# A change to a kernel

A Trainium2 kernel in Tile for eight cores. Each change is traced through the code before it is run; then its result is given, and at the end why.

## The inputs

From the reference program:

~~~python
kernel_name = 'mk_recurrent_d1_jaxref_r8_216fce'
_drawn_inputs = setup_float32
def setup_float32(seed: int=0):
    np.random.seed(seed)
    _w = jnp.asarray
    def _L0_attn_setup():
        import jax, jax.numpy as jnp
        import numpy as np
        B, T, C, H = (2, 256, 256, 16)
        HD = C // H
        BASE = 10000.0
        def _rope_tables(seq_len, d):
            p = jnp.arange(d // 2, dtype=jnp.float32)
            theta = jnp.power(BASE, -2.0 ** p / d)
            pos = jnp.arange(1, seq_len + 1, dtype=jnp.float32)[:, None]
            c = pos * theta
            ang = jnp.concatenate([c, c], axis=-1)
            return (jnp.cos(ang), jnp.sin(ang))
        def _rope(x):
            d = x.shape[-1]
            cos, sin = _rope_tables(x.shape[-2], d)
            half = d // 2
            x_rot = jnp.concatenate([-x[..., half:], x[..., :half]], axis=-1)
            return x * cos + x_rot * sin
        key = jax.random.key(0)
        k1, k2, k3 = jax.random.split(key, 3)
        x = jax.random.normal(k1, (B, T, C), dtype=jnp.float32)
        Wqkv = jax.random.normal(k2, (3 * C, C), dtype=jnp.float32) * 0.02
        bqkv = jnp.zeros((3 * C,), dtype=jnp.float32)
        Wo = jax.random.normal(k3, (C, C), dtype=jnp.float32) * 0.02
        bo = jnp.zeros((C,), dtype=jnp.float32)
        return {'x': x, 'Wqkv': Wqkv, 'bqkv': bqkv, 'Wo': Wo, 'bo': bo}
    _L0_attn_in = _L0_attn_setup()
    def _L0_ffn_setup():
        import math
        import jax, jax.numpy as jnp
        import numpy as np
        DIM = 256
        RANK = 8
        B, T = (4, 512)
        def _orthogonal(key, n):
            a = jax.random.normal(key, (n, n), dtype=jnp.float32)
            q, r = jnp.linalg.qr(a)
            q = q * jnp.sign(jnp.diagonal(r))[None, :]
            return q
        key = jax.random.key(0)
        kx, kf = jax.random.split(key)
        x = jax.random.normal(kx, (B, T, DIM), dtype=jnp.float32)
        fkeys = jax.random.split(kf, RANK)
        factors = jnp.stack([_orthogonal(fkeys[r], DIM) * (r + 1) ** (-0.5) for r in range(RANK)])
        bias = jnp.zeros((DIM,), dtype=jnp.float32)
        return {'x': x, 'factors': factors, 'bias': bias}
    _L0_ffn_in = _L0_ffn_setup()
    _d = {'L0_attn_x': _L0_attn_in['x'], 'L0_attn_Wqkv': _L0_attn_in['Wqkv'], 'L0_attn_bqkv': _L0_attn_in['bqkv'], 'L0_attn_Wo': _L0_attn_in['Wo'], 'L0_attn_bo': _L0_attn_in['bo'], 'L0_ffn_factors': _L0_ffn_in['factors'], 'L0_ffn_bias': _L0_ffn_in['bias']}
    _x0 = _d['L0_attn_x']
    _d['L0_attn_x'] = jax.random.normal(jax.random.fold_in(jax.random.key(0), 1), (4, 512, 256), dtype=_x0.dtype)
    del _x0
    return _d
def setup_float32(seed=0):
    import zlib
    import numpy as np
    out = dict(_drawn_inputs(seed))
    spreads = {'L0_attn_bqkv': (0.0, 0.754), 'L0_attn_bo': (0.0, 0.397), 'L0_ffn_bias': (0.0, 0.8)}
    factors = {'L0_attn_Wqkv': 8.0, 'L0_attn_Wo': 4.974}
    for name, (base, spread) in spreads.items():
        noise = np.random.default_rng([zlib.crc32(name.encode()), seed]).standard_normal(out[name].shape)
        drawn = base * np.exp(spread * noise) if base else spread * noise
        out[name] = jnp.asarray(drawn.astype(out[name].dtype))
    for name, factor in factors.items():
        out[name] = (out[name] * factor).astype(out[name].dtype)
    return out
def setup_inputs():
    return {k: jnp.asarray(v).astype(jnp.bfloat16) for k, v in setup_float32(0).items()}
~~~

## The kernel

This version passes the check below. Lines that stand in the diff are not repeated here, as marked.

~~~python
import numpy as np
import ml_dtypes
import concourse.bass as bass
from concourse import mybir
from concourse.libnrt import PhysicalAddress, get_dma_mask_from_physical, logical_to_physical_core_id
F32 = mybir.dt.float32
BF = mybir.dt.bfloat16
F16 = mybir.dt.float16
AF = mybir.ActivationFunctionType
OP = mybir.AluOpType
AX = mybir.AxisListType
PSUM = bass.MemoryType.PSUM
POOL = mybir.EngineType.Pool
MROW = 22
def input_shard_spec():
    return {"L0_attn_x": (("core_a", "core_b"), None, None)}
def _consts():
    ident = np.eye(128)
    sel = np.zeros((128, 256))
    for h in range(8):
        base = (h // 4) * 128 + (h % 4) * 32
        for e in range(16):
            sel[h * 16 + e, base + e] = 1.0
        for d in range(8):
            sel[h * 16 + d + 8, base + 16 + d] = -1.0
            sel[h * 16 + d, base + 16 + d + 8] = 1.0
    for j in range(8):
        sel[:, 32 * j + MROW] = 0.0
    dup = np.zeros((128, 128))
    for a in range(128):
        for b in range(128):
            if a // 32 == b // 32 and a % 16 == b % 16 and a % 32 != MROW and b % 32 != MROW:
# ... lines 33 to 39 stand in the diff
    c = (pos * theta).astype(np.float32)
    ang = np.concatenate([c, c], axis=-1).astype(np.float64)
    tab = np.zeros((128, 512))
    for j in range(4):
# ... lines 44 to 57 stand in the diff
    here = int(arm) % 128
    return (PhysicalAddress.from_phys(phys, node_id=arm.node_id_4), get_dma_mask_from_physical(here, phys),
            bin(get_dma_mask_from_physical(phys, here)).count("1"))
def kernel(tc, ins, outs):
    nc = tc.nc
    x = ins["L0_attn_x"]
    wqkv, bqkv = ins["L0_attn_Wqkv"], ins["L0_attn_bqkv"]
# ... lines 65 to 213 stand in the diff
                    nc.tensor.matmul(hps[:, tp], lhs.rearrange("p q o -> p (q o)"), fsum[:, cc], start=(cc == 0), stop=False)
                nc.tensor.matmul(hps[:, tp], ones[:], fbr[:], start=False, stop=True)
            nc.scalar.activation(th[:], hps[:], AF.Tanh, scale=0.5)
# ... lines 217 to 320 stand in the diff
~~~

## The check

Each version is built for the chip and then run in the instruction-level simulator with its race detector on. The run must end, and the outputs must be finite and agree with the reference within bounds. A version can fail by a data race, a semaphore race, a deadlock, NaN or inf, wrong values, a read of memory that it has not written, or a refusal by the build. The simulator fills memory that was never written with NaN and refuses most reads of bytes that still belong to an earlier tile. Tile gives a tile its slot at its first write; tiles of one tag take their slots in the order in which the code first writes them, while other ready work may be reordered; a deadlock over slots is found when the kernel is built.

## Change 1, to the kernel above

~~~diff
--- before.py
+++ after.py
@@ -33,7 +33,9 @@
                 dup[a, b] = 0.25
     q = np.arange(128)
     mask = np.where(q[None, :] > q[:, None], -1.0e30, 0.0)
-    main = np.concatenate([ident, sel, dup, mask], axis=1).astype(ml_dtypes.bfloat16)
+    neg = np.zeros((128, 4))
+    neg[MROW::32, 2:] = -1.0
+    main = np.concatenate([ident, sel, dup, mask, neg], axis=1).astype(ml_dtypes.bfloat16)
     p = np.arange(8, dtype=np.float32)
     theta = np.power(np.float32(10000.0), (-(np.float32(2.0) ** p) / np.float32(16))).astype(np.float32)
     pos = np.arange(1, 513, dtype=np.float32)[:, None]
@@ -44,14 +46,12 @@
         tab[32 * j:32 * j + 16] = np.cos(ang).T
         tab[32 * j + 16:32 * j + 32] = np.sin(ang).T
         tab[32 * j + MROW] = 1.0
-    cv = np.zeros((128, 4), dtype=np.float32)
-    cv[MROW::32, 2:] = -1.0
     perm = np.zeros((2, 128, 128))
     for par in range(2):
         for i in range(64):
             perm[par, 2 * i + par, i] = 1.0
             perm[par, 2 * i + 1 - par, 64 + i] = 1.0
-    return main, tab.astype(np.float16), cv, perm.astype(ml_dtypes.bfloat16)
+    return main, tab.astype(np.float16), perm.astype(ml_dtypes.bfloat16)
 def _peer(arm, r):
     base = arm.logical - arm.logical % 8
     phys = logical_to_physical_core_id(base + r, arm.node_id_4)
@@ -65,149 +65,143 @@
     wo, bo = ins["L0_attn_Wo"], ins["L0_attn_bo"]
     fac, fb = ins["L0_ffn_factors"], ins["L0_ffn_bias"]
     out = outs[0]
-    main_np, tab_np, cv_np, perm_np = _consts()
+    main_np, tab_np, perm_np = _consts()
     main_d = nc.inline_tensor(main_np, name="c_main")
     tab_d = nc.inline_tensor(tab_np, name="c_tab")
-    cv_d = nc.inline_tensor(cv_np, name="c_cv")
     perm_d = nc.inline_tensor(perm_np, name="c_perm")
     hp_g = nc.gpsimd.partition_id() % 2
     hp_t = nc.tensor.partition_id() % 2
     with tc.tile_pool(name="sb", bufs=1) as sb, \
-            tc.tile_pool(name="mm", bufs=3, space=PSUM) as pmm, \
-            tc.tile_pool(name="py", bufs=1, space=PSUM) as py, \
-            tc.tile_pool(name="pms", bufs=1, space=PSUM) as pms:
-        nc.scalar.preload_act_table(AF.Sqrt)
+            tc.tile_pool(name="p1", bufs=2, space=PSUM) as pp1, \
+            tc.tile_pool(name="p2", bufs=3, space=PSUM) as pp2, \
+            tc.tile_pool(name="pym", bufs=1, space=PSUM) as pym:
         xr = sb.tile([128, 4, 256], BF, name="xr")
+        cm = sb.tile([128, 644], BF, name="cm")
+        wr = sb.tile([128, 6, 256], BF, name="wr")
+        bcol = sb.tile([128, 6], BF, name="bcol")
+        tab = sb.tile([128, 512], F16, name="tab")
+        fr = sb.tile([128, 2, 8, 256], BF, name="fr")
+        wor = sb.tile([128, 2, 256], BF, name="wor")
+        fbr = sb.tile([1, 256], BF, name="fbr")
+        bor = sb.tile([1, 256], BF, name="bor")
+        perm = sb.tile([128, 128], BF, name="perm")
+        xq = sb.tile([128, 2, 256], BF, name="xq")
         xv = x.rearrange("one (t p) c -> p (one t) c", p=128)
         nc.sync.dma_start(out=xr[:, 0:2], in_=xv[:, 0:2])
-        cm = sb.tile([128, 640], BF, name="cm")
         nc.scalar.dma_start(out=cm[:], in_=main_d[:, :])
         nc.sync.dma_start(out=xr[:, 2:4], in_=xv[:, 2:4])
-        wr = sb.tile([128, 6, 256], BF, name="wr")
+        nc.scalar.dma_start(out=bcol[:], in_=bqkv.rearrange("(r p) -> p r", p=128), allow_slow_non_contiguous=True)
         nc.sync.dma_start(out=wr[:], in_=wqkv.rearrange("(r p) c -> p r c", p=128))
-        cv = sb.tile([128, 4], F32, name="cv")
-        nc.scalar.dma_start(out=cv[:], in_=cv_d[:, :])
-        bcol = sb.tile([128, 6], BF, name="bcol")
-        nc.scalar.dma_start(out=bcol[:], in_=bqkv.rearrange("(r p) -> p r", p=128), allow_slow_non_contiguous=True)
-        tab = sb.tile([128, 512], F16, name="tab")
-        nc.sync.dma_start(out=tab[:], in_=tab_d[:, :])
-        fr = sb.tile([128, 2, 8, 256], BF, name="fr")
-        for cc in range(2):
-            nc.sync.dma_start(out=fr[:, cc], in_=fac.rearrange("r (cc p) e -> cc p r e", p=128)[cc])
-        wor = sb.tile([128, 2, 256], BF, name="wor")
+        nc.scalar.dma_start(out=tab[:], in_=tab_d[:, :])
+        fv = fac.rearrange("r (cc p) e -> p cc r e", p=128)
+        for k in range(2):
+            for cc in range(2):
+                nc.sync.dma_start(out=fr[:, cc, 4 * k:4 * k + 4], in_=fv[:, cc, 4 * k:4 * k + 4])
         nc.sync.dma_start(out=wor[:], in_=wo.rearrange("(r p) c -> p r c", p=128))
-        fbr = sb.tile([1, 256], BF, name="fbr")
-        nc.scalar.dma_start(out=fbr[:], in_=fb[:].unsqueeze(0))
-        bor = sb.tile([1, 256], BF, name="bor")
-        nc.scalar.dma_start(out=bor[:], in_=bo[:].unsqueeze(0))
+        nc.gpsimd.dma_start(out=perm[:], in_=perm_d[bass.ds(hp_g, 1), :, :].rearrange("o p c -> p (o c)"))
+        for t2 in range(2):
+            nc.gpsimd.dma_start(
+                out=xq[64 * t2:64 * t2 + 64],
+                in_=x.rearrange("one (tp t2 q hh) c -> t2 q (one tp) hh c", tp=2, t2=2, hh=2)[t2][:, :, bass.ds(hp_g, 1), :].rearrange("q a o c -> q a (o c)"))
+        nc.gpsimd.dma_start(out=fbr[:], in_=fb[:].unsqueeze(0))
+        nc.gpsimd.dma_start(out=bor[:], in_=bo[:].unsqueeze(0))
         ident = cm[:, 0:128]
         sel = cm[:, 128:384]
         dup = cm[:, 384:512]
         mask = cm[:, 512:640]
+        neg = cm[:, 640:644]
+        ones = sb.tile([1, 128], BF, name="ones")
+        half = sb.tile([1, 128], BF, name="half")
+        mxp = [[sb.tile([128, 128], BF, name=f"mxp{t}{g}") for g in range(2)] for t in range(4)]
+        vt = sb.tile([128, 4, 8, 17], BF, name="vt")
+        maskw = sb.tile([128, 512], BF, name="maskw")
         eps = sb.tile([128, 1], F32, name="eps")
-        nc.vector.memset(eps[:], 1e-5)
-        ones = sb.tile([1, 128], BF, name="ones")
-        nc.gpsimd.memset(ones[:], 1.0)
-        half = sb.tile([1, 128], BF, name="half")
-        nc.gpsimd.memset(half[:], 0.5)
-        mxp = [[sb.tile([128, 128], BF, name=f"mxp{t}{g}") for g in range(2)] for t in range(4)]
-        for t in range(4):
+        gat = {1: sb.tile([128, 8, 256], BF, name="gat1"), 3: sb.tile([128, 8, 256], BF, name="gat3"), 0: sb.tile([128, 8, 256], BF, name="gat0")}
+        yr = {1: sb.tile([128, 64], BF, name="yr1"), 3: sb.tile([128, 128], BF, name="yr3"), 0: sb.tile([128, 64], BF, name="yr0")}
+        yt = {1: sb.tile([128, 2, 64], BF, name="yt1"), 3: sb.tile([128, 2, 128], BF, name="yt3"), 0: sb.tile([128, 2, 64], BF, name="yt0")}
+        nc.gpsimd.memset(maskw[:, 0:384], 0.0)
+        nc.gpsimd.tensor_copy(maskw[:, 384:512], mask)
+        nc.gpsimd.memset(vt[:, :, :, 16:17], 1.0)
+        for t in (1, 2, 3, 0):
             for g in range(2):
                 nc.gpsimd.memset(mxp[t][g][:], 0.0)
-        vt = sb.tile([128, 4, 8, 17], BF, name="vt")
-        nc.gpsimd.memset(vt[:, :, :, 16:17], 1.0)
-        gat = [sb.tile([128, 8, 256], BF, name=f"gat{t}") for t in range(4)]
-        for t in range(4):
-            nc.gpsimd.memset(gat[t][:], 0.0)
-        yr = [sb.tile([128, 64], BF, name=f"yr{t}") for t in range(4)]
-        perm = sb.tile([128, 128], BF, name="perm")
-        nc.gpsimd.dma_start(out=perm[:], in_=perm_d[bass.ds(hp_g, 1), :, :].rearrange("o p c -> p (o c)"))
-        xq = sb.tile([128, 2, 256], BF, name="xq")
-        for t2 in range(2):
-            nc.gpsimd.dma_start(
-                out=xq[64 * t2:64 * t2 + 64],
-                in_=x.rearrange("one (tp t2 q hh) c -> t2 q (one tp) hh c", tp=2, t2=2, hh=2)[t2][:, :, bass.ds(hp_g, 1), :].rearrange("q a o c -> q a (o c)"))
+        nc.gpsimd.memset(ones[:], 1.0)
+        nc.gpsimd.memset(half[:], 0.5)
+        for k in (1, 3, 0):
+            nc.gpsimd.memset(gat[k][:].bitcast(F32), 0.0)
         def wrow(s, cc):
             return wr[:, bass.ds(hp_t + 2 * s, 1), cc * 128:(cc + 1) * 128].rearrange("p o c -> p (o c)")
         wqk = sb.tile([128, 2, 2, 256], BF, name="wqk")
-        ps = pmm.tile([128, 2, 512], F32, tag="mm", name="ps")
-        for which in range(2):
-            for cc in range(2):
-                nc.tensor.matmul(ps[:, which, cc * 256:(cc + 1) * 256], wrow(which, cc), sel, start=True, stop=True)
-        nc.scalar.copy(wqk[:, 0].rearrange("p a b -> p (a b)"), ps[:, 0])
-        nc.vector.tensor_copy(wqk[:, 1].rearrange("p a b -> p (a b)"), ps[:, 1])
         wv = sb.tile([128, 2, 128], BF, name="wv")
         wot = sb.tile([128, 2, 256], BF, name="wot")
-        ps = pms.tile([128, 2, 128], BF, tag="ms", name="ps")
-        for cc in range(2):
-            nc.tensor.transpose(ps[:, cc], wrow(2, cc), ident)
-        nc.scalar.copy(wv[:], ps[:])
-        bps = pms.tile([128, 4], F32, tag="ms", name="bps")
-        for s in range(2):
-            for g in range(2):
-                nc.tensor.matmul(bps[:, 2 * s + g:2 * s + g + 1], sel[:, g * 128:(g + 1) * 128],
-                                 bcol[:, bass.ds(hp_t + 2 * s, 1)], start=True, stop=True)
         bpos = sb.tile([128, 4], F32, name="bpos")
-        nc.vector.tensor_tensor(bpos[:], bps[:], cv[:], OP.add)
         xn = sb.tile([128, 4, 256], BF, name="xn")
         st = sb.tile([128, 4, 6], F32, name="st")
         mv = sb.tile([128, 4, 2], F32, name="mv")
         rs = sb.tile([128, 4], F32, name="rs")
         xnt = sb.tile([128, 2, 512], BF, name="xnt")
-        for hf in range(2):
+        qs = sb.tile([128, 2, 512], BF, name="qs")
+        ks = sb.tile([128, 2, 512], BF, name="ks")
+        qd = sb.tile([128, 2, 512], BF, name="qd")
+        fsum = sb.tile([128, 2, 256], BF, name="fsum")
+        th = sb.tile([128, 2, 256], F32, name="th")
+        hh = sb.tile([128, 2, 256], F32, name="hh")
+        g2t = sb.tile([128, 2, 256], F32, name="g2t")
+        xg = sb.tile([128, 2, 256], F32, name="xg")
+        cb = sb.tile([128, 256], F32, name="cb")
+        junk = sb.tile([128, 512], BF, name="junk")
+        ym = pym.tile([128, 512], F32, name="ym")
+        fps = ym[:].rearrange("p (a b) -> p a b", a=2)
+        qp2 = ym[:, 136:392]
+        def stat(t):
+            nc.vector.bn_stats(st[:, t], xr[:, t])
+        def aggr(t):
+            nc.vector.bn_aggr(mv[:, t], st[:, t])
+        def rstd(hf):
             hs = slice(2 * hf, 2 * hf + 2)
-            for t in (2 * hf, 2 * hf + 1):
-                nc.vector.bn_stats(st[:, t], xr[:, t])
-                nc.vector.bn_aggr(mv[:, t], st[:, t])
             nc.scalar.activation(rs[:, hs], mv[:, hs, 1], AF.Sqrt, bias=eps[:])
             nc.vector.reciprocal(rs[:, hs], rs[:, hs])
-            for t in (2 * hf, 2 * hf + 1):
-                nc.vector.tensor_scalar(xn[:, t], xr[:, t], mv[:, t, 0:1], rs[:, t:t + 1], OP.subtract, OP.mult)
-            xp = pmm.tile([128, 2, 256], BF, tag="mm", name="xp")
+        def norm(t):
+            nc.vector.tensor_scalar(xn[:, t], xr[:, t], mv[:, t, 0:1], rs[:, t:t + 1], OP.subtract, OP.mult)
+        def xtr(hf):
+            xp = pp2.tile([128, 2, 256], BF, tag="s2", name="xp")
             for t in range(2):
                 for cc in range(2):
                     nc.tensor.transpose(xp[:, cc, t * 128:(t + 1) * 128], xn[:, 2 * hf + t, cc * 128:(cc + 1) * 128], ident)
             nc.scalar.copy(xnt[:, :, 256 * hf:256 * hf + 256], xp[:])
-        nc.scalar.preload_act_table(AF.Exp)
-        qs = sb.tile([128, 2, 512], BF, name="qs")
-        ks = sb.tile([128, 2, 512], BF, name="ks")
-        qd = sb.tile([128, 2, 512], BF, name="qd")
-        for hf in range(2):
+        def proj(s, hf):
             c = slice(256 * hf, 256 * hf + 256)
-            for s, dst in ((0, qs), (1, ks)):
-                pp = pmm.tile([128, 2, 512], F32, tag="mm", name="pp")
-                for g in range(2):
-                    for cc in range(2):
-                        nc.tensor.matmul(pp[:, g, 0:256], wqk[:, s, cc, g * 128:(g + 1) * 128], xnt[:, cc, c],
-                                         start=(cc == 0), stop=(cc == 1))
-                    nc.vector.scalar_tensor_tensor(dst[:, g, c], pp[:, g, 0:256], bpos[:, 2 * s + g:2 * s + g + 1], tab[:, c], OP.add, OP.mult)
-            qdp = pms.tile([128, 2, 256], F32, tag="ms", name="qdp")
+            pj = pp1.tile([128, 2, 512], F32, tag="s1", name="pj")
+            for g in range(2):
+                for cc in range(2):
+                    nc.tensor.matmul(pj[:, g, 0:256], wqk[:, s, cc, g * 128:(g + 1) * 128], xnt[:, cc, c],
+                                     start=(cc == 0), stop=(cc == 1))
+            return pj
+        def rope(s, hf, pj):
+            c = slice(256 * hf, 256 * hf + 256)
+            dst = (qs, ks)[s]
+            for g in range(2):
+                nc.vector.scalar_tensor_tensor(dst[:, g, c], pj[:, g, 0:256], bpos[:, 2 * s + g:2 * s + g + 1], tab[:, c], OP.add, OP.mult)
+        def double(hf):
+            c = slice(256 * hf, 256 * hf + 256)
+            qdp = pp2.tile([128, 2, 256], F32, tag="s2", name="qdp")
             for g in range(2):
                 nc.tensor.matmul(qdp[:, g], dup, qs[:, g, c], start=True, stop=True)
             nc.scalar.copy(qd[:, :, c], qdp[:])
-            vps = pms.tile([128, 2, 128], F32, tag="ms", name="vps")
+        def vproj(hf):
+            vps = pp2.tile([128, 2, 128], F32, tag="s2", name="vps")
             for kl in range(2):
                 kb = 2 * hf + kl
                 for cc in range(2):
                     nc.tensor.matmul(vps[:, kl], xnt[:, cc, kb * 128:(kb + 1) * 128], wv[:, cc], start=(cc == 0), stop=(cc == 1))
             nc.scalar.copy(vt[:, 2 * hf:2 * hf + 2, :, 0:16], vps[:].rearrange("p k (h d) -> p k h d", h=8))
-        g2t = sb.tile([128, 2, 256], F32, name="g2t")
-        xg = sb.tile([128, 2, 256], F32, name="xg")
-        def gate():
-            fsum = sb.tile([128, 2, 256], BF, name="fsum")
-            fps = pmm.tile([128, 2, 256], F32, tag="mm", name="fps")
-            for r in range(8):
-                nc.tensor.matmul(fps[:], ident, fr[:, :, r, :], start=(r == 0), stop=(r == 7))
-            nc.scalar.mul(fsum[:], fps[:], float(1.0 / np.sqrt(8.0)))
-            wps = pms.tile([128, 2, 256], BF, tag="ms", name="wps")
-            for cc in range(2):
-                for rb in range(2):
-                    w = wor[:, rb].rearrange("p (k c) -> p k c", k=2)[:, bass.ds(hp_t if cc == 0 else 1 - hp_t, 1), :]
-                    nc.tensor.transpose(wps[:, cc, rb * 128:(rb + 1) * 128], w.rearrange("p o c -> p (o c)"), ident)
-            nc.scalar.mul(wot[:], wps[:], 0.5)
-            th = sb.tile([128, 2, 256], F32, name="th")
-            hh = sb.tile([128, 2, 256], F32, name="hh")
-            hps = pms.tile([128, 2, 256], F32, tag="ms", name="hps")
+        def fadd(r0, r1):
+            for r in range(r0, r1):
+                nc.tensor.matmul(fps, ident, fr[:, :, r, :], start=(r == 0), stop=(r == 7))
+            if r1 == 8:
+                nc.scalar.mul(fsum[:], fps, float(1.0 / np.sqrt(8.0)))
+        def gate1():
+            hps = pp2.tile([128, 2, 256], F32, tag="s2", name="hps")
             for tp in range(2):
                 for cc in range(2):
                     lhs = xnt[:, cc].rearrange("p (tp q hh) -> p tp q hh", tp=2, hh=2)[:, tp, :, bass.ds(hp_t, 1)]
@@ -217,104 +211,229 @@
             nc.scalar.copy(hh[:], hps[:])
             nc.gpsimd.tensor_tensor(th[:], th[:], hh[:], OP.mult)
             nc.gpsimd.tensor_tensor(g2t[:], th[:], hh[:], OP.add)
-            cps = pms.tile([128, 256], F32, tag="ms", name="cps")
+        def wotr():
+            wps = pp2.tile([128, 2, 256], BF, tag="s2", name="wps")
+            for cc in range(2):
+                for rb in range(2):
+                    w = wor[:, rb].rearrange("p (k c) -> p k c", k=2)[:, bass.ds(hp_t if cc == 0 else 1 - hp_t, 1), :]
+                    nc.tensor.transpose(wps[:, cc, rb * 128:(rb + 1) * 128], w.rearrange("p o c -> p (o c)"), ident)
+            nc.scalar.mul(wot[:], wps[:], 0.5)
+        def gate2():
+            cps = pp2.tile([128, 256], F32, tag="s2", name="cps")
             for cc in range(2):
                 nc.tensor.matmul(cps[:], bcol[:, bass.ds(4 + hp_t if cc == 0 else 5 - hp_t, 1)].to_broadcast([128, 128]), wot[:, cc], start=(cc == 0), stop=False)
             nc.tensor.matmul(cps[:], half[:], bor[:], start=False, stop=True)
-            cb = sb.tile([128, 256], F32, name="cb")
             nc.scalar.copy(cb[:], cps[:])
             nc.gpsimd.tensor_tensor(xg[:], g2t[:], cb[:].unsqueeze(1).to_broadcast([128, 2, 256]), OP.mult)
             nc.gpsimd.tensor_tensor(xg[:], xg[:], xq[:], OP.add)
-        qd2 = {}
-        pts = {}
-        yps = {}
-        def rowmax(t, g):
+        units = [(1, (0, 1)), (2, (0,)), (2, (1,)), (3, (0,)), (3, (1,)), (0, (0, 1))]
+        n = len(units)
+        s1t, s2t, qd2, pts = {}, {}, {}, {}
+        def S1(i, p):
+            t, gs = units[i]
             nk = 128 * (t + 1)
-            s1 = [pmm.tile([128, 2, 512], F32, tag="mm", name="s1") for _ in range(2)]
-            for j in range(4):
-                r = slice(32 * j, 32 * j + 32)
-                nc.tensor.matmul(s1[j // 2][:, j % 2, 0:nk], qd[r, g, 128 * t:128 * t + 128], ks[r, g, 0:nk], start=True, stop=True)
-            for j in range(4):
-                nc.tensor.matmul(s1[j // 2][:, j % 2, nk - 128:nk], ident, mask, start=False, stop=True, skip_group_check=True)
-            for jp in range(2):
-                mo = mxp[t][g][:].rearrange("p (j e) -> p j e", e=32)[:, 2 * jp:2 * jp + 2, MROW]
-                nc.vector.tensor_reduce(mo, s1[jp][:, :, 0:nk], AX.X, OP.max)
-        def qmax(t, g):
-            qp2 = pms.tile([128, 128], F32, tag="ms", name="qp2")
-            nc.tensor.matmul(qp2[:], dup, qs[:, g, 128 * t:128 * t + 128], start=True, stop=False)
-            nc.tensor.matmul(qp2[:], mxp[t][g][:], ident, start=False, stop=True)
-            qd2[t, g] = sb.tile([128, 128], BF, name=f"qd2{t}{g}")
-            nc.scalar.copy(qd2[t, g][:], qp2[:])
-        def probs(t, g):
+            ps = pp1.tile([128, 2, 512], F32, tag="s1", name="s1")
+            for gi, g in enumerate(gs):
+                for j in (2 * p, 2 * p + 1):
+                    r = slice(32 * j, 32 * j + 32)
+                    s1t[i, g, j] = ps[:, j % 2, gi * nk:gi * nk + nk]
+                    nc.tensor.matmul(s1t[i, g, j], qd[r, g, 128 * t:128 * t + 128], ks[r, g, 0:nk],
+                                     start=True, stop=True)
+        def red(i, p):
+            t, gs = units[i]
             nk = 128 * (t + 1)
-            s2 = [pmm.tile([128, 2, 512], F32, tag="mm", name="s2") for _ in range(2)]
-            for kb in range(t + 1):
-                for j in range(4):
-                    r = slice(32 * j, 32 * j + 32)
-                    nc.tensor.matmul(s2[j // 2][:, j % 2, kb * 128:kb * 128 + 128], ks[r, g, kb * 128:(kb + 1) * 128],
-                                     qd2[t, g][r, :], start=True, stop=True)
-            for j in range(4):
-                nc.tensor.matmul(s2[j // 2][:, j % 2, nk - 128:nk], mask, ident, start=False, stop=True, skip_group_check=True)
-            pt = sb.tile([128, 4, 512], BF, name=f"pt{t}{g}")
-            for jp in range(2):
-                nc.scalar.activation(pt[:, 2 * jp:2 * jp + 2, 0:nk], s2[jp][:, :, 0:nk], AF.Exp)
-            pts[t, g] = pt
-        def pv(t, g):
-            if g == 0:
-                yps[t] = py.tile([128, 8, 17], F32, tag="y", name="yps")
-            for j in range(4):
+            for j in (2 * p, 2 * p + 1):
+                for g in gs:
+                    nc.vector.tensor_tensor_reduce(junk[:, 0:nk], s1t[i, g, j], maskw[:, 512 - nk:512], 1.0, -3.0e38, OP.add, OP.max,
+                                                   mxp[t][g][:, 32 * j + MROW:32 * j + MROW + 1])
+        def qmax(i):
+            t, gs = units[i]
+            ng = len(gs)
+            for gi, g in enumerate(gs):
+                o_ = qp2[:, gi * 128:gi * 128 + 128]
+                nc.tensor.matmul(o_, dup, qs[:, g, 128 * t:128 * t + 128], start=True, stop=False)
+                nc.tensor.matmul(o_, mxp[t][g][:], ident, start=False, stop=True)
+            qd2[i] = sb.tile([128, ng, 128], BF, name=f"qd2{i}")
+            nc.scalar.copy(qd2[i][:].rearrange("p g q -> p (g q)"), qp2[:, 0:128 * ng])
+            pts[i] = sb.tile([128, 4, ng, 128 * (t + 1)], BF, name=f"pt{i}")
+        def S2(i, js):
+            t, gs = units[i]
+            nk = 128 * (t + 1)
+            for j in js:
+                s2t[i, j] = pp2.tile([128, 512], F32, tag="s2", name="s2")
+            for gi, g in enumerate(gs):
                 for kb in range(t + 1):
-                    nc.tensor.matmul(yps[t][:, 4 * g + j, :], pts[t, g][:, j, kb * 128:(kb + 1) * 128], vt[:, kb, 4 * g + j, :],
-                                     start=(kb == 0), stop=(kb == t))
-        yts = {}
-        def fin1(t, cc_):
+                    for j in js:
+                        r = slice(32 * j, 32 * j + 32)
+                        c0 = gi * nk + 128 * kb
+                        nc.tensor.matmul(s2t[i, j][:, c0:c0 + 128], ks[r, g, kb * 128:(kb + 1) * 128], qd2[i][r, gi, :],
+                                         start=(gi == 0 and kb == 0), stop=True, skip_group_check=True)
+            for j in js:
+                for gi in range(len(gs)):
+                    c0 = gi * nk + 128 * t
+                    nc.tensor.matmul(s2t[i, j][:, c0:c0 + 128], mask, ident, start=False, stop=True, skip_group_check=True)
+        def expo(i, j):
+            t, gs = units[i]
+            w = 128 * (t + 1) * len(gs)
+            nc.scalar.activation(pts[i][:, j].rearrange("p g k -> p (g k)"), s2t[i, j][:, 0:w], AF.Exp)
+        yv = ym[:, 0:136].rearrange("p (h d) -> p h d", h=8)
+        def pv(i, j):
+            t, gs = units[i]
+            for gi, g in enumerate(gs):
+                for kb in range(t + 1):
+                    nc.tensor.matmul(yv[:, 4 * g + j, :], pts[i][:, j, gi, kb * 128:(kb + 1) * 128], vt[:, kb, 4 * g + j, :],
+                                     start=(kb == 0), stop=(kb == t), skip_group_check=True)
+        grp = {1: (1,), 2: (2, 3), 3: (2, 3), 0: (0,)}
+        ybs = {}
+        def fin1a(t):
             rl = sb.tile([128, 8], F32, name=f"rl{t}")
-            nc.vector.reciprocal(rl[:], yps[t][:, :, 16])
-            yb = sb.tile([128, 8, 16], BF, name=f"yb{t}")
-            nc.vector.tensor_tensor(yb[:], yps[t][:, :, 0:16], rl[:].unsqueeze(2).to_broadcast([128, 8, 16]), OP.mult)
-            ytp = pms.tile([128, 128], F32, tag="ms", name="ytp")
-            nc.tensor.matmul(ytp[:], yb[:].rearrange("p h d -> p (h d)"), perm[:], start=True, stop=True)
-            yt = yts[t] = sb.tile([128, 128], BF, name=f"yt{t}")
-            nc.scalar.copy(yt[:], ytp[:])
+            nc.vector.reciprocal(rl[:], yv[:, :, 16])
+            yb = ybs[t] = sb.tile([128, 8, 16], BF, name=f"yb{t}")
+            nc.vector.tensor_tensor(yb[:], yv[:, :, 0:16], rl[:].unsqueeze(2).to_broadcast([128, 8, 16]), OP.mult)
+        def fin1b(t):
+            ytp = pp2.tile([128, 2, 64], F32, tag="s2", name="ytp")
+            nc.tensor.matmul(ytp[:].rearrange("p a b -> p (a b)"), ybs[t][:].rearrange("p h d -> p (h d)"), perm[:], start=True, stop=True)
+            k = grp[t][-1]
+            c0 = 64 * grp[t].index(t)
+            nc.scalar.copy(yt[k][:, :, c0:c0 + 64], ytp[:])
+        def exch(k, cc_):
             for arm in tc.SwitchCoreId([POOL], n=128):
                 me = arm.logical % 8
                 to, dmask, n_in = _peer(arm, me ^ 1)
-                cc_.remote_dma(yr[t][:], yt[:, 64:128], remote_sem=cc_.sems[t], pid=to.pnc, routing_id=to.rid, dma_engine_mask=dmask)
-                cc_.wait_inc(cc_.sems[t], n_in, acquire=[yr[t][:]])
-        def fin2(t, cc_):
-            tp, t2 = t // 2, t % 2
-            pr = slice(64 * t2, 64 * t2 + 64)
-            sps = pms.tile([128, 256], F32, tag="ms", name="sps")
-            nc.tensor.matmul(sps[pr], yts[t][:, 0:64], wot[:, 0], start=True, stop=False)
-            nc.tensor.matmul(sps[pr], yr[t][:], wot[:, 1], start=False, stop=True)
-            tmp = sb.tile([128, 256], F32, name=f"tmp{t}")
-            nc.vector.tensor_tensor(tmp[pr], sps[pr], g2t[pr, tp], OP.mult)
-            nc.vector.tensor_tensor(gat[t][pr, 0, :], tmp[pr], xg[pr, tp], OP.add)
+                cc_.remote_dma(yr[k][:], yt[k][:, 1, :], remote_sem=cc_.sems[k], pid=to.pnc, routing_id=to.rid, dma_engine_mask=dmask)
+                cc_.wait_inc(cc_.sems[k], n_in, acquire=[yr[k][:]])
+        spss, tmps = {}, {}
+        def rows(k):
+            return slice(0, 128) if k == 3 else slice(64, 128) if k == 1 else slice(0, 64)
+        def fin2a(k):
+            pr = rows(k)
+            sps = spss[k] = pp2.tile([128, 256], F32, tag="s2", name="sps")
+            nc.tensor.matmul(sps[pr], yt[k][:, 0, :], wot[:, 0], start=True, stop=False)
+            nc.tensor.matmul(sps[pr], yr[k][:], wot[:, 1], start=False, stop=True)
+        def fin2b(k):
+            pr, tp = rows(k), k // 2
+            tmp = sb.tile([128, 256], F32, name=f"tmp{k}")
+            nc.vector.tensor_tensor(tmp[pr], spss[k][pr], g2t[pr, tp], OP.mult)
+            (nc.vector if k == 0 else nc.gpsimd).tensor_tensor(gat[k][pr, 0, :], tmp[pr], xg[pr, tp], OP.add)
+        def gather(k, cc_):
+            pr = rows(k)
             for arm in tc.SwitchCoreId([POOL], n=128):
                 me = arm.logical % 8
                 to, dmask, _ = _peer(arm, 0)
                 if me == 0:
-                    cc_.wait_inc(cc_.sems[4 + t], sum(_peer(arm, r)[2] for r in range(1, 8)), acquire=[gat[t][:]])
+                    cc_.wait_inc(cc_.sems[4 + k], sum(_peer(arm, r)[2] for r in range(1, 8)), acquire=[gat[k][:]])
                 else:
-                    cc_.remote_dma(gat[t][pr, me, :], gat[t][pr, 0, :], remote_sem=cc_.sems[4 + t], pid=to.pnc, routing_id=to.rid,
+                    cc_.remote_dma(gat[k][pr, me, :], gat[k][pr, 0, :], remote_sem=cc_.sems[4 + k], pid=to.pnc, routing_id=to.rid,
                                    dma_engine_mask=dmask)
-            nc.sync.dma_start(out=out.rearrange("b (t q hh) c -> t q b hh c", t=4, hh=2)[t],
-                              in_=gat[t][pr].rearrange("p (b hh) c -> p b hh c", hh=2))
-        units = [(t, g) for t in range(4) for g in range(2)]
-        with tc.collective(replica_groups=[list(range(8))], shared_outs=[gt[:] for gt in gat] + [yy[:] for yy in yr], sems=8) as cc_:
-            gate()
-            rowmax(*units[0])
-            for i, u in enumerate(units):
-                qmax(*u)
-                if i + 1 < len(units):
-                    rowmax(*units[i + 1])
-                probs(*u)
+            ov = out.rearrange("b (t q hh) c -> t q b hh c", t=4, hh=2)
+            for i_, t in enumerate(grp[k]):
+                q = slice(64 * (t % 2), 64 * (t % 2) + 64)
+                nc.sync.dma_start(out=ov[t], in_=gat[k][q].rearrange("p (b hh) c -> p b hh c", hh=2))
+        ENG = mybir.EngineType
+        with tc.collective(replica_groups=[list(range(8))], shared_outs=[gt[:] for gt in gat.values()] + [yy[:] for yy in yr.values()], sems=8) as cc_, \
+                tc.manual_schedule(engines={ENG.PE, ENG.Activation, ENG.DVE}):
+            nc.scalar.preload_act_table(AF.Sqrt)
+            nc.vector.memset(eps[:], 1e-5)
+            stat(0)
+            stat(1)
+            aggr(0)
+            aggr(1)
+            rstd_h0 = rstd
+            nc.scalar.activation(rs[:, 0:2], mv[:, 0:2, 1], AF.Sqrt, bias=eps[:])
+            stat(2)
+            nc.vector.reciprocal(rs[:, 0:2], rs[:, 0:2])
+            norm(0)
+            norm(1)
+            xtr(0)
+            stat(3)
+            aggr(2)
+            aggr(3)
+            nc.scalar.activation(rs[:, 2:4], mv[:, 2:4, 1], AF.Sqrt, bias=eps[:])
+            nc.scalar.preload_act_table(AF.Exp)
+            pw = pp1.tile([128, 2, 512], F32, tag="s1", name="pw")
+            for s in range(2):
+                for cc in range(2):
+                    nc.tensor.matmul(pw[:, s, cc * 256:(cc + 1) * 256], wrow(s, cc), sel, start=True, stop=True)
+            bps = pp2.tile([128, 4], F32, tag="s2", name="bps")
+            for s in range(2):
+                for g in range(2):
+                    nc.tensor.matmul(bps[:, 2 * s + g:2 * s + g + 1], sel[:, g * 128:(g + 1) * 128],
+                                     bcol[:, bass.ds(hp_t + 2 * s, 1)], start=True, stop=True)
+            nc.vector.reciprocal(rs[:, 2:4], rs[:, 2:4])
+            norm(2)
+            norm(3)
+            nc.scalar.copy(wqk[:, 0].rearrange("p a b -> p (a b)"), pw[:, 0])
+            nc.vector.tensor_copy(wqk[:, 1].rearrange("p a b -> p (a b)"), pw[:, 1])
+            nc.vector.tensor_tensor(bpos[:], bps[:], neg, OP.add)
+            pvw = pp2.tile([128, 2, 128], BF, tag="s2", name="pvw")
+            for cc in range(2):
+                nc.tensor.transpose(pvw[:, cc], wrow(2, cc), ident)
+            nc.scalar.copy(wv[:], pvw[:])
+            xtr(1)
+            pj = proj(0, 0)
+            rope(0, 0, pj)
+            pj = proj(1, 0)
+            rope(1, 0, pj)
+            vproj(0)
+            double(0)
+            fadd(0, 4)
+            S1(0, 0)
+            red(0, 0)
+            S1(0, 1)
+            red(0, 1)
+            pj = proj(0, 1)
+            rope(0, 1, pj)
+            pj = proj(1, 1)
+            rope(1, 1, pj)
+            double(1)
+            S1(1, 0)
+            red(1, 0)
+            vproj(1)
+            fadd(4, 8)
+            ends = {0: 1, 2: 2, 4: 3, 5: 0}
+            for i in range(n):
+                qmax(i)
                 if i > 0:
-                    pv(*units[i - 1])
-                    if units[i - 1][1] == 1:
-                        fin1(units[i - 1][0], cc_)
-                    elif units[i - 1][0] > 0:
-                        fin2(units[i - 1][0] - 1, cc_)
-            pv(*units[-1])
-            fin1(3, cc_)
-            fin2(3, cc_)
+                    expo(i - 1, 3)
+                if i < n - 1:
+                    S1(i + 1, 1)
+                    red(i + 1, 1)
+                S2(i, [0, 1, 2])
+                expo(i, 0)
+                expo(i, 1)
+                expo(i, 2)
+                if i > 0:
+                    pv(i - 1, 3)
+                    if i - 1 in ends:
+                        fin1a(ends[i - 1])
+                S2(i, [3])
+                if i + 2 < n:
+                    S1(i + 2, 0)
+                    red(i + 2, 0)
+                for j in range(3):
+                    pv(i, j)
+                if i == 0:
+                    wotr()
+                    gate1()
+                if i == 1:
+                    gate2()
+                if i - 1 in ends:
+                    fin1b(ends[i - 1])
+                    if ends[i - 1] in gat:
+                        exch(ends[i - 1], cc_)
+                if i - 2 in ends and ends[i - 2] in gat:
+                    k = ends[i - 2]
+                    fin2a(k)
+                    fin2b(k)
+                    gather(k, cc_)
+            expo(n - 1, 3)
+            pv(n - 1, 3)
+            fin1a(0)
+            fin1b(0)
+            exch(0, cc_)
+            fin2a(3)
+            fin2b(3)
+            gather(3, cc_)
+            fin2a(0)
+            fin2b(0)
+            gather(0, cc_)
~~~

### Trace

1. Hunks in order.
 - `_consts`: `neg` becomes columns 640:644 of `main`; `cv` goes.
 - Pools: `p1` (bufs 2, tag s1), `p2` (bufs 3, tag s2) and `pym` (one tile, `ym`).
 - Loads: tiles are declared early, queues change, and `fr` comes in four pieces.
 - Set-up: `maskw`, `junk`, and three `gat`, `yr` and `yt` tiles keyed 1, 3, 0.
 - `fps`, `qp2` and `yv` become views of `ym`.
 - Row maximum: `tensor_tensor_reduce` against `maskw`.
 - S2: one bank per j, with a start only on the first matmul.
 - Tail: tiles t=2 and t=3 share one exchange and one gather; semaphores are `sems[k]` and `sems[4 + k]`.
 - Body: PE, Activation and DVE run in written order under `manual_schedule`.

2. PSUM space. `pj`, `s1` and `pw` are `[128, 2, 512]` F32, which is 4 KiB or two banks, times 2 gives 4. The s2 tiles are at most 2 KiB, times 3 gives 3 banks. `ym` is 512 F32, one bank. The sum is 8 of 8 banks, so it fits exactly.

3. Constants. `neg[MROW::32, 2:] = -1.0` is exact in bf16. `bpos` is `bps` plus `neg`, one PSUM input and one SBUF input. For s=1, columns 2 and 3 get -1, and `tab[32 * j + MROW] = 1.0`, so `ks` row 22 holds -1 as it did with `cv`. The tile `cm` is 644 wide, matching 128+256+128+128+4.

4. Can the written order of three engines deadlock over s1? The allocations run `pw`, pj, pj, S1(0,0), S1(0,1), pj, pj, S1(1,0), S1(1,1), S1(2,0) and on. Each is read by the `rope` or `red` next to it before the second following allocation. `pw` is copied out before `xtr(1)`, ahead of the first pj. Program order is itself a legal order.

5. The same question for s2, three slots.
 - `S2(i, [0, 1, 2])` takes all three. The previous holder, `s2t[i-1, 3]`, is read by `expo(i - 1, 3)` earlier in the same trip.
 - `S2(i, [3])` comes after `expo(i, 0)` to `expo(i, 2)`.
 - `s2t[i, 3]` stays live to the next trip. Allocations after it: i=0 wps, hps (2); i=1 cps, ytp (2); i=2 sps (1); i=3 ytp (1); i=4 none; i=5 ytp (1).
 - Two at most leaves its slot alone even under strict rotation.
 - After the loop, `expo(n - 1, 3)` precedes the next ytp. No cycle appears.

6. Do the three users of the `ym` bank clear each other's accumulation? The Trainium skill's PSUM page says a first matmul clears the bits of the whole bank on its quadrants, never the data.
 - `fps`: `fadd(0, 4)` opens and `fadd(4, 8)` closes; S1, proj, double and vproj between them use other pools. `qmax(0)` comes later.
 - `qmax`: each g is a start followed at once by its closing matmul.
 - `pv`: for each head the kb loop runs without interruption.
 - No group is open when another start arrives. Finished heads in columns 0:136 keep their data when qmax writes 136:392.

7. Bank conflict on `ym`: ACT copies `qp2` and DVE reads `yv` while PE writes next. All are views of one tile, and Tile serialises two engines on the same bank within a tensor. `fin1a` reads before `pv(i, 0)` is written in program order, so heads of the next t cannot overwrite first.

8. S2 starts, unit 0 (t=1, both g, nk=256). Columns are c0 = 0, 128, 256, 384. Only c0=0 starts, clearing the bank; the others find clear bits and overwrite. Masks then add at c0=128 and 384, whose bits are set. A start for each block would have cleared the g=0 diagonal's bit before its mask. For unit 3 (t=3, one g) columns 0 to 384 are written and the mask lands at 384. Each bank has only row tile j until the 128-row mask matmul, which shares j's rows.

9. S1: bank `j % 2` receives g=0 and g=1 of the same j, each one whole matmul. Widths are 512, 384, 384, 512, 512, 256, all within a bank.

10. `red`: for nk=256, `maskw[:, 256:512]` is 128 zeros then the causal mask. Pool fills `maskw` from `cm` before the first use. The initial value -3.0e38 is below any score. The target is the one bf16 column `32 * j + MROW` that `tensor_reduce` also filled with a max. Does an accumulator output in bf16 trip a builder check? The reduction is a max and the Trainium skill does not say, so some doubt stays. `junk` is only written, by one engine.

11. First reads. The first half's `qs`, `ks`, `qd` precede S1(0,*), which needs queries 128:256 and keys 0:256. S1(1,0) follows `double(1)`. `vt` is complete after `vproj(1)`, before the loop. `red(1, 0)` precedes the loop and `red(1, 1)` runs in trip 0, so `qmax(1)` has all of `mxp[2][0]`. `fsum` closes before `gate1`; `wot` is written at trip 0, ahead of `gate2` and `fin2a`.

12. Unit ends: `ends = {0: 1, 2: 2, 4: 3, 5: 0}`. In trip 1, `pv(0, 3)` finishes t=1 and `fin1a(1)` follows. For t=2, g=0 heads are finished by `pv(1, 3)` in trip 2 and g=1 by `pv(2, 3)` in trip 3; `fin1a(2)` comes then. `exch` runs for 1, 3, 0 only, so t=2 and t=3 fill `yt[3]` columns 0:64 and 64:128 before one send.

13. Rows: k=1 gives 64:128, k=0 gives 0:64, k=3 all 128, with tp 0, 0, 1. `g2t` partition q covers t2 = q // 64, which agrees. The output loop reads `gat[3]` at 0:64 for t=2 and 64:128 for t=3.

14. Semaphores: indices 1, 3, 0 and 5, 7, 4 of 8, each with one exchange or one gather. Core 0's gather(k) waits on senders that need only their pair's exch(k). `exch(0)` needs nothing from gather(3). No cross-core cycle. `gat` is zeroed before the collective in which it is listed under `shared_outs`.

15. Pool operands: th, hh, g2t, xg, tmp and gat are all SBUF, as that engine requires. The added `pt` and `maskw` tiles are a few KiB each, far from the limit.

16. Weighing. No fault follows from the printed lines. The riskiest new access is the shared `ym` bank, closed by contiguous start-to-stop groups and same-tile bank ordering; next are S2's start-less blocks, closed by `start=(gi == 0 and kb == 0)` on each bank. The bf16 max accumulator is the remaining unknown. The forecast is that the version should pass.

Verdict before the run: it passes the check (chance of passing: 77 in 100).

### Result

The version passed the check.

## Why change 1 passed

A near version read memory that it had not written, or went out of bounds:

~~~text
concourse.bass_interp.WorkerFailure: Worker process crashed during simulation: 1 (exit code 1), 2 (exit code 1), 3 (exit code 1), 4 (exit code 1), 5 (exit code 1), 6 (exit code 1), 7 (exit code 1), 8 (exit code 1)
Worker 1 raised RuntimeError: Attempt to read data for sbuf tensor qd_186 (id: 50) accessed memory that's uninitialized
(The other workers' errors are in this exception's `raised`, and on stderr.)
~~~

From that version to this one:

~~~diff
--- before.py
+++ after.py
@@ -384,9 +384,9 @@
             pj = proj(0, 1)
             rope(0, 1, pj)
-            S1(1, 0)
-            red(1, 0)
             pj = proj(1, 1)
             rope(1, 1, pj)
             double(1)
+            S1(1, 0)
+            red(1, 0)
             vproj(1)
             fadd(4, 8)
@@ -396,5 +396,5 @@
                 if i > 0:
                     expo(i - 1, 3)
-                if 0 < i < n - 1:
+                if i < n - 1:
                     S1(i + 1, 1)
                     red(i + 1, 1)
@@ -402,4 +402,5 @@
                 expo(i, 0)
                 expo(i, 1)
+                expo(i, 2)
                 if i > 0:
                     pv(i - 1, 3)
@@ -412,5 +413,4 @@
                 for j in range(3):
                     pv(i, j)
-                expo(i, 2)
                 if i == 0:
                     wotr()
~~~

The written order of the body decides whether a tile's bytes exist when they are read: Tile makes a read wait only for writes that stand above it in the code, and `tc.manual_schedule(engines={ENG.PE, ENG.Activation, ENG.DVE})` keeps that order on the three engines. The fragile place is unit 1, `(2, (0,))`. `S1(1, 0)` reads `qd[r, g, 128 * t:128 * t + 128]` with t=2, that is queries 256:384, and `ks[r, g, 0:384]`. Those `qd` columns are written only by `double(1)`, through `nc.scalar.copy(qd[:, :, c], qdp[:])` with c = 256:512; `ks` columns 256:512 come from `rope(1, 1, pj)`. Here both calls stand before `S1(1, 0)`.

The near version put `S1(1, 0)` between `rope(0, 1, pj)` and `proj(1, 1)`. At that point only `double(0)` had filled `qd`, columns 0:256. The message names `qd_186` as uninitialized, which is that read.

The same diff also widens the guard from `0 < i < n - 1` to `i < n - 1`. With the old guard `S1(1, 1)` and `red(1, 1)` never ran, so `s2t` for unit 1 would rest on maxima missing for heads j=2, 3, whose `mxp` columns would still be zero. The diff also moves `expo(i, 2)` ahead of the `pv(i, j)` loop; in the near version `pv(i, 2)` would have read `pts[i][:, 2]` before it was written. Neither consequence was run: the read of `qd` stopped the program first.

On a chip. No chip run of this version is shown, and a pass in the simulator leaves that open.

The trace in hindsight. The forecast was right. Step 11 decided it: it places `S1(1,0)` after `double(1)`, and notes that `red(1, 1)` runs in trip 0 before `qmax(1)`. The counts in step 5 stand on a recount: at i=0 `wotr` allocates one `wps` and `gate1` one `hps`, and at i=3 there is one `ytp` and no `sps`, since i-2=1 is not in `ends`. No step that the forecast rests on is false. The pass settles the doubt in step 10 about the bf16 accumulator column for build and simulator. Step 15 calls the `pt` tiles added, which is loose: the kernel before held eight of 4 KiB per partition, and this one holds six of 2 to 4 KiB. It gave no byte total for SBUF; the build settles the space.

To carry over. When a change fixes engine order by hand and splits a tensor's fill into halves, take each early-issued matmul's column range and find the call that wrote those columns above it; check loop guards for the first trip as well.
